# A change to a kernel

A Trainium2 kernel in raw Bass. Each change is traced through the code before it is run; then its result is given, and at the end why.

## The inputs

From the reference program:

~~~python
kernel_name = 'mk_conv_preact_d2_conv_nhwc256_51bfb6'
~~~

The reference program's inputs, by name, type and shape:

~~~text
x: float32 [2, 128, 256, 256]
L0_conv_w_in: float32 [768, 256]
L0_conv_b_in: float32 [768]
L0_conv_w_out: float32 [256, 256]
L0_conv_b_out: float32 [256]
L1_conv_w_f1: float32 [128, 128]
L1_conv_b_f1: float32 [128]
L1_conv_w_f2: float32 [64, 128]
L1_conv_b_f2: float32 [64]
L1_conv_w_v: float32 [128, 128]
L1_conv_b_v: float32 [128]
~~~

## The kernel

This version passes the check below. Parts that the changes do not touch are left out, as marked.

~~~python
import numpy as np
import concourse.bass as bass
from concourse import mybir
from contextlib import ExitStack
def preact_attention_warp_kernel(nc, x, w_in_t, b_in_cols, b_in_v, w_out_t, b_out_rows,
                                 w_f1_t, b_f1_col, w_f2_t, b_f2_rows, w_v_t, b_v_rows,
                                 grid_blocks, window_origins, strip_base, strip_shift, out):
    f32 = mybir.dt.float32
    i32 = mybir.dt.int32
    ALU = mybir.AluOpType
    ACT = mybir.ActivationFunctionType
    X = mybir.AxisListType.X
    ds = bass.ds
    B, T, F, C = x.shape
    P = 128
    NF, NC_ = F // P, C // P
    HEADS, BAND = 4, 16
    D = C // HEADS
    SCALE = float(D) ** -0.5
    WIN = P + 2 * BAND
    WLO = [0, F - WIN]
# ... lines 22 to 24 left out
    H, W = F, C
    WH = 32
    CI = T // WH
    ENTRY = 4 * CI
    TH = 8
# ... lines 30 to 33 left out
    TR = 4
    TCH = H // TR
    UR, UC = 16, 32
    BR = P // UC
    UB = UR // BR
# ... lines 39 to 45 stand in the diff
    MARGIN = 16
    XE, YE = W + XW, H + YT
    VR = 16
    NGH = UB * (WH - WW)
    NFB = UB * WW
    PAIRS = UNITS // 2
    PART = 65535 // (16 * NGH)
    PARTS = -(-PAIRS // PART)
    x1 = nc.dram_tensor("x1_scratch", [B, T, F, C], f32).ap()
    tables = [[nc.dram_tensor(f"neighbour_table_{b}_{j}", [H * W * TH, ENTRY], f32).ap()
               for j in range(TABLES)] for b in range(B)]
    windows = [nc.dram_tensor(f"window_table_{b}", [WW, XE, YE * CI], f32).ap() for b in range(B)]
    bf16 = mybir.dt.bfloat16
    ctx = ExitStack()
    with ctx:
        def sb(name, shape, dt=f32):
            return ctx.enter_context(nc.sbuf_tensor(name, shape, dt))
        def sem(name):
            return ctx.enter_context(nc.semaphore(name))
        def shared(name, words):
            space = sb(name, [P, words])
            def layout():
                at = [0]
                def take(shape):
                    n = int(np.prod(shape[1:]))
                    at[0] += n
                    assert at[0] <= words, (name, at[0])
                    flat = space[:, at[0] - n:at[0]]
                    names = "abcde"[:len(shape) - 1]
                    if len(names) == 1:
                        return flat
                    return flat.rearrange(f"p ({' '.join(names)}) -> p {' '.join(names)}",
                                          **dict(zip(names, shape[1:])))
# ... lines 79 to 85 stand in the diff
        wout = sb("wout", [P, NC_, C])
        bqk = sb("bqk", [P, 6])
        bv_in = sb("bv_in", [P, C])
        bo = sb("bo", [P, C])
# ... lines 90 to 95 left out
        ident = sb("ident", [P, P])
# ... lines 97 to 101 left out
        shift = sb("shift", [P, TX])
# ... lines 103 to 130 left out
        PSTEP = F + WLO[1]
# ... lines 132 to 142 left out
        w_in = sb("w_in", [P, 2, UR, UC])
        w_u = warp_space([P, UR, UC])
# ... lines 145 to 149 left out
        x_bias = sb("x_bias", [P, NP])
        x_bias_t = sb("x_bias_t", [P, 2, NP])
        SHP = [P, UB, WH, 2]
        pos = warp_space(SHP)
# ... lines 154 to 156 left out
        over = warp_space(SHP)
# ... lines 158 to 160 left out
        outside = sb("outside", [P, 2, UB, WW], i32)
        out_f = sb("out_f", [P, UB, WW])
        any_out = sb("any_out", [P, 1])
        flag = sb("flag", [1, 2], i32)
        idx_f = sb("idx_f", [P, UB, WH])
        idx = sb("idx", [P, 2, UB, WH], i32)
# ... lines 167 to 178 stand in the diff
        bank += [pair_bank[k // 2][:, k % 2, :] for k in range(4)]
        bank += [ctx.enter_context(nc.psum_tensor(f"bank{k}", [P, 512], f32)) for k in (6, 7)]
        consts_loaded = sem("consts_loaded")
        consts_built = sem("consts_built")
# ... lines 183 to 218 left out
        table_stored = [sem(f"table_stored{k}") for k in range(TR)]
        table_chain = sem("table_chain")
        table_begin_chain = sem("table_begin_chain")
        grid_chain = sem("grid_chain")
# ... lines 223 to 228 stand in the diff
        hmid_ready = sem("hmid_ready")
        flow_done = sem("flow_done")
        mean_ready = sem("mean_ready")
        mean_done = sem("mean_done")
# ... lines 233 to 241 left out
        xrep_done = sem("xrep_done")
        hx_ready = sem("hx_ready")
        act_chain = sem("act_chain")
        window_done = sem("window_done")
        prod_ready = sem("prod_ready")
        reduced = sem("reduced")
        gathered = [[[sem(f"gathered{b}_{part}_{k}") for k in range(2)] for part in range(PARTS)] for b in range(B)]
# ... lines 249 to 253 left out
        warped_ready = sem("warped_ready")
        warped_t = sem("warped_t")
        y_ready = sem("y_ready")
        y_stored = [sem(f"y_stored{k}") for k in range(2)]
# ... lines 258 to 265 stand in the diff
        def scores_of(h, w):
            z = h // 2 * 2 + w
            k, at = (3 + h % 2, z * WIN) if z < 3 else (5, h % 2 * WIN)
            return bank[k][:, at:at + WIN]
        def wait(eng, s, value):
            if not (isinstance(value, int) and value <= 0):
                eng.wait_ge(s, value)
        class Chain:
            def __init__(self, eng, s, base):
                self.eng, self.s, self.base, self.n = eng, s, base, 0
            def link(self, ins):
# ... lines 277 to 284 stand in the diff
                    stats_body(2 * b, i)
                stats_end(2 * b)
                att_loads(b)
                front(b, 0, 0)
                step(b, 0, 0), step(b, 0, 1)
                with eng.Fori(1, T // 2 - 1) as i:
# ... lines 291 to 305 left out
                table_end(b)
                warp_begin(b)
                warp_unit(b, 0, 0, 0), warp_unit(b, 0, 1, 0)
                for part, lo, hi in parts(1, PAIRS - 1):
# ... lines 310 to 315 stand in the diff
                if a < z:
                    yield part, a, z
        def tile_at(c):
            return c // TX, c % TX
        def stats_source(s):
            src = (x if s % 2 == 0 else x1)[s // 2]
# ... lines 322 to 324 left out
        def _(sp):
            for dst, src in ((win, w_in_t.rearrange("(k p) o -> p k o", p=P)),
# ... lines 327 to 331 left out
                sp.dma_start(dst.ap(), src).then_inc(consts_loaded, 16)
            def stats_body(s, i):
                src = stats_source(s)
                if s % 2 and isinstance(i, int) and i == 0:
                    for k in range(2):
                        sp.wait_ge(x1_stored[k], 16 * (T // 2) * (s // 2 + 1))
                for k in range(2):
                    wait(sp, rows_read, s * SCH + 2 * i + k - 1)
                    sp.dma_start(rows_in[:, k], src[:, ds((2 * i + k) * SR, SR), :]).then_inc(rows_loaded[k], 16)
            def load_x(b, t, k):
                sp.dma_start(x_in[:, k], x[b, t].rearrange("(q p) c -> p q c", p=P)).then_inc(x_loaded[k], 16)
            def att_loads(b):
                wait(sp, x1_ready, b * T)
                load_x(b, 0, 0)
                load_x(b, 1, 1)
            def step(b, pair, k, last=False):
                t = 2 * pair + k
                sp.wait_ge(x1_ready, b * T + t + 1)
                sp.dma_start(x1[b, t].rearrange("(q p) c -> p q c", p=P), x1_out[:, k]).then_inc(x1_stored[k], 16)
                if not (isinstance(t, int) and t + 2 >= T):
                    load_x(b, t + 2, k)
            def load_t(b, c, k):
                sp.dma_start(t_in[:, k], x1[b, :, ds(c * TR, TR), :]).then_inc(t_loaded[k], 16)
# ... lines 355 to 364 left out
            def store_entry(b, row, k):
                sp.wait_ge(entry_ready, b * H + row + 1)
                for j in range(TABLES):
                    dst = tables[b][j].rearrange("(y q p h) e -> y p q (h e)", y=H, p=P, h=TH)
                    run = TH * ENTRY
                    sp.dma_start(dst[row], entries[:, k, :, j * run:(j + 1) * run]).then_inc(table_stored[k], 16)
            def table_chunk(b, group, j, k):
# ... lines 372 to 378 left out
                if not (isinstance(c, int) and c + 2 >= TCH):
                    sp.wait_ge(t_u_ready, b * TCH + c + 1)
                    load_t(b, c + 2, k)
            def table_end(b):
                store_entry(b, H - 1, TR - 1)
            def store_windows(b, group):
                sp.wait_ge(vrows_ready, (b * (H // VR) + group + 1) * VR)
                n = 0
                for x0, q, np_ in ((0, 0, P), (P, 1, P), (W, 0, XW)):
                    for below in (0, H):
# ... lines 389 to 391 left out
                        dst = windows[b].rearrange("h x y -> x h y")[x0:x0 + np_, :, ds((group * VR + below) * CI, rows * CI)]
                        sp.dma_start(dst, vrows[0:np_, q].rearrange("p h y c -> p h (y c)")[:, :, 0:rows * CI]
                                     ).then_inc(vrows_stored, 16)
            def load_w(b, c, k):
                ty, tx = tile_at(c)
                sp.dma_start(w_in[:, k], x1[b, :, ds(ty * UR, UR), ds(tx * UC, UC)]).then_inc(w_loaded[k], 16)
            def load_windows(b, c, k):
                ty, tx = tile_at(c)
                wait(sp, window_done, (b * UNITS + c - 1) * UB * CH)
                sp.sem_inc(windows_begun, 1)
                with sp.Fori(0, NP) as j:
                    for a in range(2):
                        cx = sp.value_load(centre_i[0:1, ds(2 * j + a, 1), 0])
                        cy = sp.value_load(centre_i[0:1, ds(2 * j + a, 1), 1])
# ... lines 406 to 415 stand in the diff
                sp.wait_ge(centre_ready, b + 1)
                load_windows(b, 0, 0)
            def warp_unit(b, pair, k, part, last=False):
# ... lines 419 to 434 stand in the diff
            for k in range(TR):
                sp.wait_ge(table_stored[k], 16 * TABLES * (H // TR) * B)
        @block.gpsimd
        def _(pool):
            chain = Chain(pool, pool_chain, 0)
            chain.link(pool.memset(ident[:, :], 0.0))
            pool.affine_select(out=ident[:, :], in_=ident[:, :], compare_op=ALU.not_equal, fill=1.0,
                               base=0, pattern=[[-1, P]], channel_multiplier=1).then_inc(consts_built, 1)
# ... lines 443 to 462 left out
            def unit(b, pair, k, part):
                m = b * UNITS + 2 * pair + k
                pool.wait_ge(idx_ready, m + 1)
                wait(pool, warped_ready, m - 1)
# ... lines 467 to 497 left out
        def _(dve):
# ... lines 499 to 586 left out
            def table_begin(b):
# ... lines 588 to 594 left out
                dve.tensor_copy(t_u0[:, W:W + 1], t_u0[:, 0:1]).then_inc(t_u0_ready, 1)
                table_norm(b, 0, 0)
            def table_norm(b, pair, k):
# ... lines 598 to 601 left out
                wait(dve, value_done, b * (H + 1) + c * TR - TR)
                ch.link(normalise(ch, t_u[:, k, :, 0:W], t_in[:, k], 2 * b + 1, [P, TR, W]))
                dve.tensor_copy(t_u[:, k, :, W:W + 1], t_u[:, k, :, 0:1]).then_inc(t_u_ready, 1)
            def table_chunk(b, group, j, k):
# ... lines 606 to 611 left out
                for r in range(TR):
                    row = c * TR + r
                    dve.wait_ge(value_done, b * (H + 1) + row + 1)
                    wait(dve, table_stored[r], 16 * TABLES * (b * TCH + c))
                    table_top(r, r)
            def table_top(k, slot_bank):
                for q in range(2):
                    src = bank[2 + slot_bank][:, q * 2 * T:(q + 1) * 2 * T].rearrange("p (s h c) -> p h s c", s=2, c=CI)
                    dst = entries[:, k, q, :].rearrange("p (h e) -> p h e", e=ENTRY)[:, :, 0:2 * CI]
                    last = dve.tensor_tensor(dst.rearrange("p h (s c) -> p h s c", c=CI), src,
# ... lines 622 to 624 left out
            def table_end(b):
# ... lines 626 to 628 left out
            def normalised(b, k, tx):
                mean = mean_c[2 * b + 1][:, ds(tx * UC, UC)].unsqueeze(1).to_broadcast([P, UR, UC])
                rstd = rstd_c[2 * b + 1][:, ds(tx * UC, UC)].unsqueeze(1).to_broadcast([P, UR, UC])
                return mean, rstd
            def find_centres(b):
# ... lines 634 to 639 stand in the diff
                dve.wait_ge(hmid_ready, b * (UNITS + 1) + 1)
                ch.link(dve.tensor_reduce(mean_hmid[:, :], hmid2[0][:, :], X, ALU.add))
                dve.tensor_scalar(mean_rep[:, :], mean_hmid[:, :].to_broadcast([P, P]), 1.0 / (UB * P), None, ALU.mult
# ... lines 643 to 651 left out
                for a in range(2):
                    rows = slice(XW * a, XW * (a + 1))
                    part = lambda t: t[rows, 0:WW, 0].rearrange("p (j a) -> p j a", a=2)[:, :, a]
                    bias = bf2[rows, 0:2 * WW].rearrange("p (j a d) -> p j a d", a=2, d=2)[:, :, a, 0]
# ... lines 656 to 660 left out
            def prep(b, pair, k):
                c = 2 * pair + k
                ty, tx = tile_at(c)
                m = b * UNITS + c
# ... lines 665 to 733 stand in the diff
            def tile_origin(c, u):
# ... lines 735 to 770 stand in the diff
                        ins = dve.tensor_tensor(four[:, u * n:(u + 1) * n].rearrange("p h (n c) -> p (h n) c", c=CI),
                                                near[:, k, u, lo:hi].rearrange("p h (n c) -> p (h n) c", c=CI),
                                                wts[:, k, u, lo:hi].rearrange("p h y x -> p (h y x)").unsqueeze(2)
                                                .to_broadcast([P, n * 4, CI]), ALU.mult)
                    ch.link(ins)
                    for u in range(UB):
                        ins = dve.tensor_reduce(dst[:, u, lo:hi, :],
                                                four[:, u * n:(u + 1) * n].rearrange("p h (n c) -> p h c n", c=CI),
                                                X, ALU.add)
                    if lo:
                        ch.link(ins)
                    else:
                        ins.then_inc(reduced_all, 1)
# ... lines 784 to 799 stand in the diff
            pe.wait_ge(consts_built, N_BUILT)
            def nothing(*a, **k):
                pass
# ... lines 803 to 807 left out
            def front(b, pair, k):
                n = b * T + 2 * pair + k
                pe.wait_ge(x_loaded[k], 16 * (b * (T // 2) + pair + 1))
                wait(pe, x1_ready, n - 1)
# ... lines 812 to 829 left out
            def step(b, pair, k, last=False):
# ... lines 831 to 856 left out
                for h in range(HEADS):
# ... lines 858 to 863 left out
                    if h % 2:
                        ins.then_inc(att_done, 1)
                pe.wait_ge(att_ready, 2 * (n + 1))
                for q in range(NF):
                    for c in range(NC_):
                        ins = nc.tensor.matmul(bank[0][:, q * C:(q + 1) * C], att_t[:, c, q * P:(q + 1) * P],
                                               wout[:, c, :], start=(c == 0), stop=(c == NC_ - 1))
                ins.then_inc(y_done, 1)
            def values(rows, k):
                for q in range(2):
                    for s in range(2):
                        at = (2 * q + s) * T
                        ins = nc.tensor.matmul(bank[2 + k][:, at:at + T], rows[:, q * P + s:q * P + s + P],
                                               wv[:, :], start=True, stop=True)
                ins.then_inc(value_done, 1)
            def table_chunk(b, group, j, k):
# ... lines 880 to 882 left out
                for r in range(TR):
                    wait(pe, top_ready, b * (H + 1) + c * TR + r - TR + 1)
                    values(t_u[:, k, r, :], r)
            def table_end(b):
# ... lines 887 to 893 left out
            def find_centres(b):
                if b:
                    pe.wait_ge(flag_ready, b * UNITS)
                hidden(mean_ready, 2 * b + 1)
# ... lines 898 to 915 stand in the diff
                nc.tensor.matmul(bank[q % 2][:, 0:CP * P], ones_rows[:, :],
                                 base_rows[:, :, :].rearrange("p j n -> p (j n)"), start=True, stop=False)
                for j in range(CP):
                    ins = nc.tensor.matmul(bank[q % 2][:, j * P:(j + 1) * P], wrep[:, g * CP + j, :],
                                           hmid2[k][:, u * P:(u + 1) * P], start=False, stop=j == CP - 1)
                ins.then_inc(xrep_done, 1)
            def window_part(n, q, k):
                u, g = q // CH, q % CH
# ... lines 924 to 944 stand in the diff
                for q in range(UB * CH):
# ... lines 946 to 958 stand in the diff
            def nothing(*a, **k):
                pass
            def stats_end(s):
                act.wait_ge(var_ready, s + 1)
                nc.scalar.activation(g_rstd[:, :], g_rstd[:, :], ACT.Sqrt).then_inc(std_ready, 1)
            def normalise(b, t):
                n = b * T + t
                act.wait_ge(xt_done, n + 1)
                wait(act, v_done, n)
                wait(act, qk_done, 4 * n)
                if isinstance(t, int) and t == 0:
                    act.wait_ge(stats_ready, 2 * b + 1)
                for c in range(NC_):
                    nc.scalar.activation(xn[:, c, :], bank[0][:, c * F:(c + 1) * F], ACT.Identity,
                                         bias=att_shift[:, b, c:c + 1], scale=att_scale[:, b, c:c + 1]
                                         ).then_inc(xn_ready, 1)
            def biases(b, t):
                n = b * T + t
                for j in range(4):
                    act.wait_ge(qk_done, 4 * n + j // 2 * 2 + 2)
                    nc.scalar.activation(qk[:, j, :], bank[2][:, j % 2 * F:(j % 2 + 1) * F], ACT.Identity,
                                         bias=bqk[:, j:j + 1], scale=1.0).then_inc(qk_ready, 1)
# ... lines 981 to 983 left out
            def exps(n, h):
# ... lines 985 to 988 left out
                ins.then_inc(exp_done, 1)
            def step(b, pair, k, last=False):
# ... lines 991 to 1005 left out
                for c in range(NC_):
                    nc.scalar.copy(att_t[:, c, :], bank[1][:, c * F:(c + 1) * F]).then_inc(att_ready, 1)
            def stores_before(group):
                return 3 * group + 3 * (min(group, AGAIN) if isinstance(group, int) else AGAIN)
            def lower(b, row, k):
                act.wait_ge(top_ready, b * (H + 1) + row + 1)
                src = entries[:, k].rearrange("p q (h e) -> p (q h) e", e=ENTRY)[:, :, 0:2 * CI]
                dst = entries[:, (k - 1) % TR].rearrange("p q (h e) -> p (q h) e", e=ENTRY)[:, :, 2 * CI:]
                nc.scalar.copy(dst, src).then_inc(entry_ready, 1)
            def table_chunk(b, group, j, k):
                pair = 2 * group + j
                c = 2 * pair + k
                for r in range(TR):
# ... lines 1019 to 1022 left out
                    if j == 0 and k == 0 and r == 0:
                        wait(act, vrows_stored, 16 * (b * N_VSTORES + stores_before(group)))
                    slot = (2 * j + k) * TR + r
                    for q in range(2):
                        src = entries[:, r, q].rearrange("p (h e) -> p h e", e=ENTRY)[:, 0:WW, 0:CI]
                        ins = nc.scalar.copy(vrows[:, q, :, slot, :], src)
                    ins.then_inc(vrows_ready, 1)
            def table_end(b):
                lower(b, H, 0)
            def relu_hidden(n, k):
                act.wait_ge(hmid_done, n)
                nc.scalar.activation(hmid2[k][:, :], bank[6][:, :], ACT.Relu, bias=bf1[:, 0:1], scale=1.0
                                     ).then_inc(hmid_ready, 1)
            def hat_y(b, c, k):
                m = b * UNITS + c
                act.wait_ge(hy_diff, m + 1)
                both = hy[:, k].rearrange("p u e -> p (u e)")
# ... lines 1040 to 1072 stand in the diff
    n, ur, uc, p = 256, 16, 32, 128
    br, ub, tx = p // uc, ur * uc // p, n // uc
    pix = lambda i: i * (n / (n - 1)) - 0.5
    pixel = np.arange(p)
    grid = np.zeros((p, n * n // p, 2), np.float32)
# ... lines 1078 to 1083 left out
            origin[:, c * ub + u] = x0 - 16, y0 - 16
    strips = np.broadcast_to((np.arange(tx) * uc / (n - 1)).astype(np.float32), (p, tx)).copy()
    base = (pix(pixel % uc) / (n / 2)).astype(np.float32)
    parts, left = [], base
# ... lines 1088 to 1094 stand in the diff
    import numpy as np
    import concourse.bacc as _bacc
    from concourse import mybir as _mybir
    from concourse.bass_utils import run_bass_kernel_spmd as _run
    a = {k: np.asarray(v) for k, v in inputs.items()}
    P = 128
# ... lines 1101 to 1123 left out
~~~

## The check

Each version is built for the chip and then run in the instruction-level simulator with its race detector on. The run must end, and the outputs must be finite and agree with the reference within bounds. A version can fail by a data race, a semaphore race, a deadlock, NaN or inf, wrong values, a read of memory that it has not written, or a refusal by the build. The simulator fills memory that was never written with NaN and refuses most reads of bytes that still belong to an earlier tile.

## Change 1, to the kernel above

~~~diff
--- before.py
+++ after.py
@@ -39,7 +39,7 @@
     TX = W // UC
     UNITS = (H // UR) * TX
     WW = 24
-    NP, CP = WW // 2, 3
+    NP, CP = WW // 2, 2
     CH = NP // CP
     XW, YW = 64, UC + 4
     YT = YW + UR - BR
@@ -79,7 +79,7 @@
                 return take
             return layout
         space_a = shared("space_a", 2 * SR * C + SCH * GROUPS * 6)
-        space_b = shared("space_b", 10240)
+        space_b = shared("space_b", 12288)
         stats_space, rows_space, hats_space = space_a(), space_a(), space_a()
         att_space, vrows_space, warp_space = space_b(), space_b(), space_b()
         win = sb("win", [P, NC_, 3 * C])
@@ -167,12 +167,12 @@
         wts = sb("wts", [P, 2, UB, WH, 2, 2])
         hy = hats_space([P, 2, UB, WW * YW])
         hx = sb("hx", [P, 2, CP, P])
-        win_v = warp_space([P, 2, NP, YT * CI])
+        win_v = warp_space([P, 2, NP, 2, YT * CI])
         near = sb("near", [P, 2, UB, WH, ENTRY])
         prod = hats_space([P, 2, 2 * CP * YW * CI])
         gprod = hats_space([P, UB * WW, ENTRY])
         gout = warp_space([P, UB, WW, CI])
-        warped = sb("warped", [P, UB, WH, CI])
+        warped = sb("warped", [P, 2, UB, WH, CI])
         y_out = sb("y_out", [P, 2, UR * UC])
         bank = [ctx.enter_context(nc.psum_tensor(f"bank{k}", [P, 512], f32)) for k in (0, 1)]
         pair_bank = [ctx.enter_context(nc.psum_tensor(f"banks{k}", [P, 2, 512], f32)) for k in (2, 4)]
@@ -223,6 +223,7 @@
         vrows_ready = sem("vrows_ready")
         vrows_stored = sem("vrows_stored")
         w_loaded = [sem(f"w_loaded{k}") for k in range(2)]
+        res_loaded = [sem(f"res_loaded{k}") for k in range(2)]
         v_loaded = [sem(f"v_loaded{k}") for k in range(2)]
         w_u_ready = sem("w_u_ready")
         hmid_done = sem("hmid_done")
@@ -258,8 +259,9 @@
         warp_chain = sem("warp_chain")
         combine_chain = sem("combine_chain")
         reduced_all = sem("reduced_all")
-        CENTRE_LINKS = 11
+        CENTRE_LINKS = 12
         CENTRE_MAX = 2.0 ** 20
+        HIDDEN_AT, FINISH_AT, FLOW_AT, HATS_AT = 2, 3, 5, 19
         AGAIN = -(-YT // VR)
         N_VSTORES = 3 * (H // VR) + 3 * AGAIN
         ATT_LINKS, TABLE_LINKS, PREP_LINKS, COMBINE_LINKS, STATS_LINKS = 9, 2, 22, 3, (9, 5)
@@ -277,8 +279,13 @@
                 self.n += 1
                 ins.then_inc(self.s, 1)
                 self.eng.wait_ge(self.s, self.base + self.n)
+            def later(self, ins):
+                self.n += 1
+                ins.then_inc(self.s, 1)
+                yield
+                self.eng.wait_ge(self.s, self.base + self.n)
         def schedule(eng, stats_body, stats_end, front, step, att_loads, table_begin, table_chunk,
-                     table_end, warp_begin, warp_unit):
+                     table_end, warp_begin, warp_unit, warp_end):
             for b in range(B):
                 stats_body(2 * b, 0)
                 with eng.Fori(1, SCH // 2) as i:
@@ -310,6 +317,7 @@
                     with eng.Fori(lo, hi) as i:
                         warp_unit(b, i, 0, part), warp_unit(b, i, 1, part)
                 warp_unit(b, PAIRS - 1, 0, PARTS - 1), warp_unit(b, PAIRS - 1, 1, PARTS - 1, last=True)
+                warp_end(b)
         def parts(lo, hi):
             for part in range(PARTS):
                 a, z = max(lo, part * PART), min(hi, (part + 1) * PART)
@@ -406,10 +414,25 @@
                         xs = (cx + (tx * UC + W - MARGIN)) & (W - 1)
                         ys = (cy + (ty * UR + H - MARGIN)) & (H - 1)
                         src = windows[b][ds(2 * j + a, 1), ds(xs, XW), ds(ys * CI, YT * CI)]
-                        sp.dma_start(win_v[XW * a:XW * (a + 1), k, ds(j, 1), :].rearrange("p a y -> p (a y)"),
+                        sp.dma_start(win_v[XW * a:XW * (a + 1), k, ds(j, 1), a, :].rearrange("p a y -> p (a y)"),
                                      src.rearrange("a x y -> (a x) y")).then_inc(v_loaded[k], 16)
+            def load_residual(b, c, k):
+                ty, tx = tile_at(c)
+                sp.dma_start(y_out[:, k].rearrange("p (r c) -> p r c", c=UC),
+                             x1[b, :, ds(ty * UR, UR), ds(tx * UC, UC)]).then_inc(res_loaded[k], 16)
+            def store_tile(b, pair, k):
+                c = 2 * pair + k
+                ty, tx = tile_at(c)
+                sp.wait_ge(y_ready, b * UNITS + c + 1)
+                sp.dma_start(out[b, :, ds(ty * UR, UR), ds(tx * UC, UC)],
+                             y_out[:, k].rearrange("p (r c) -> p r c", c=UC)).then_inc(y_stored[k], 16)
+                if not (isinstance(c, int) and c + 2 >= UNITS):
+                    sp.wait_ge(y_stored[k], 16 * (b * PAIRS + pair + 1))
+                    load_residual(b, c + 2, k)
             def warp_begin(b):
-                wait(sp, y_ready, b * UNITS)
+                for k in range(2):
+                    wait(sp, y_stored[k], 16 * b * PAIRS)
+                    load_residual(b, k, k)
                 load_w(b, 0, 0)
                 load_w(b, 1, 1)
                 sp.wait_ge(vrows_stored, 16 * (b + 1) * N_VSTORES)
@@ -419,16 +442,17 @@
                 c = 2 * pair + k
                 if not last:
                     load_windows(b, c + 1, 1 - k)
-                sp.wait_ge(y_ready, b * UNITS + c + 1)
-                ty, tx = tile_at(c)
-                sp.dma_start(out[b, :, ds(ty * UR, UR), ds(tx * UC, UC)],
-                             y_out[:, k].rearrange("p (r c) -> p r c", c=UC)).then_inc(y_stored[k], 16)
                 if not (isinstance(c, int) and c + 2 >= UNITS):
+                    sp.wait_ge(w_u_ready, b * UNITS + c + 1)
                     load_w(b, c + 2, k)
+                if not (isinstance(c, int) and c == 0):
+                    store_tile(b, pair - 1 + k, 1 - k)
+            def warp_end(b):
+                store_tile(b, PAIRS - 1, 1)
             def nothing(*a, **k):
                 pass
             schedule(sp, stats_body, nothing, nothing, step, att_loads, table_begin, table_chunk,
-                     table_end, warp_begin, warp_unit)
+                     table_end, warp_begin, warp_unit, warp_end)
             for k in range(2):
                 sp.wait_ge(y_stored[k], 16 * (UNITS // 2) * B)
                 sp.wait_ge(x1_stored[k], 16 * (T // 2) * B)
@@ -634,6 +658,7 @@
                 ch = Chain(dve, centre_chain, b * CENTRE_LINKS)
                 dve.wait_ge(w_loaded[0], 16 * (b * PAIRS + 1))
                 dve.wait_ge(vrows_stored, 16 * (b + 1) * N_VSTORES)
+                ch.link(dve.memset(win_v[:, :, :, :, :].rearrange("p k j a y -> p (k j a y)"), 0.0))
                 mean, rstd = normalised(b, 0, 0)
                 ch.link(dve.tensor_tensor(w_u[:, :, :], w_in[:, 0], mean, ALU.subtract))
                 dve.tensor_tensor(w_u[:, :, :], w_u[:, :, :], rstd, ALU.mult).then_inc(mean_ready, 1)
@@ -665,69 +690,76 @@
                 ch = Chain(dve, warp_chain, m * PREP_LINKS)
                 dve.wait_ge(w_loaded[k], 16 * (b * PAIRS + pair + 1))
                 mean, rstd = normalised(b, k, tx)
-                ch.link(dve.tensor_tensor(w_u[:, :, :], w_in[:, k], mean, ALU.subtract))
+                yield from ch.later(dve.tensor_tensor(w_u[:, :, :], w_in[:, k], mean, ALU.subtract))
                 dve.tensor_tensor(w_u[:, :, :], w_u[:, :, :], rstd, ALU.mult).then_inc(w_u_ready, 1)
-                ch.link(dve.tensor_scalar(x_bias_t[:, k, :], x_bias[:, :], shift[:, ds(tx, 1)], None, ALU.add))
+                yield
+                yield from ch.later(dve.tensor_scalar(x_bias_t[:, k, :], x_bias[:, :], shift[:, ds(tx, 1)], None, ALU.add))
                 dve.wait_ge(flow_done, m + 1)
                 flat = "p u h d -> p (u h d)"
-                ch.link(dve.tensor_tensor(pos[:, :, :, :].rearrange("p u h d -> p u (h d)"),
+                yield from ch.later(dve.tensor_tensor(pos[:, :, :, :].rearrange("p u h d -> p u (h d)"),
                                           bank[6][:, 0:UB * 2 * WH].rearrange("p (u e) -> p u e", u=UB),
                                           bf2[:, :].unsqueeze(1).to_broadcast([P, UB, 2 * WH]), ALU.add))
                 pf = pos[:, :, :, :].rearrange(flat)
-                ch.link(dve.tensor_scalar(pf, pf, W / 2.0, None, ALU.mult))
+                yield from ch.later(dve.tensor_scalar(pf, pf, W / 2.0, None, ALU.mult))
                 for d in range(2):
                     last = dve.tensor_tensor(pos[:, :, :, d], pos[:, :, :, d],
                                              grid[:, ds(c * UB, UB), d].unsqueeze(2).to_broadcast([P, UB, WH]),
                                              ALU.add)
-                ch.link(last)
+                yield from ch.later(last)
                 for d in range(2):
                     last = dve.tensor_tensor(rel[:, :, :, d], pos[:, :, 0:WW, d],
                                              centre[:, 0:WW, d].unsqueeze(1).to_broadcast([P, UB, WW]), ALU.subtract)
-                ch.link(last)
+                yield from ch.later(last)
                 first = far_off[:, :, :, :]
                 for u in range(UB):
                     last = dve.tensor_tensor(rel[:, u], rel[:, u],
                                              tile_origin(c, u).to_broadcast([P, WW, 2]), ALU.subtract)
-                ch.link(last)
+                yield from ch.later(last)
                 wait(dve, reduced, (m - 1) * UB * CH)
                 for u in range(UB):
+                    if u:
+                        yield
                     last = dve.tensor_tensor(hy[:, k, u, :].rearrange("p (h y) -> p h y", y=YW),
                                              rel[:, u, :, 1].unsqueeze(2).to_broadcast([P, WW, YW]),
                                              row_no[:, :].unsqueeze(1).to_broadcast([P, WW, YW]), ALU.subtract)
                 last.then_inc(hy_diff, 1)
+                yield
                 for u in range(UB):
                     last = dve.tensor_tensor(first[:, u], rel[:, u],
                                              half_window[:, :].unsqueeze(1).to_broadcast([P, WW, 2]), ALU.subtract)
-                ch.link(last)
+                yield from ch.later(last)
                 ff = first.rearrange(flat)
-                ch.link(dve.scalar_tensor_tensor(ff, ff, -1.0, ff, ALU.mult, ALU.max))
+                yield from ch.later(dve.scalar_tensor_tensor(ff, ff, -1.0, ff, ALU.mult, ALU.max))
                 for u in range(UB):
                     last = dve.tensor_tensor(first[:, u], first[:, u],
                                              half_window[:, :].unsqueeze(1).to_broadcast([P, WW, 2]), ALU.is_ge)
-                ch.link(last)
-                ch.link(dve.tensor_tensor(out_f[:, :, :], first[:, :, :, 0], first[:, :, :, 1], ALU.max))
+                yield from ch.later(last)
+                yield from ch.later(dve.tensor_tensor(out_f[:, :, :], first[:, :, :, 0], first[:, :, :, 1], ALU.max))
                 dve.tensor_copy(outside[:, k], out_f[:, :, :])
                 dve.tensor_reduce(any_out[:, :], out_f[:, :, :].rearrange("p u h -> p (u h)"), X, ALU.add
                                   ).then_inc(outside_ready, 1)
+                yield
                 ii, fl, ov, fr, cm = (t[:, :, :, :].rearrange(flat) for t in (pos_i, flo, over, frac, comp))
-                ch.link(dve.tensor_copy(ii, pf))
-                ch.link(dve.tensor_copy(fl, ii))
-                ch.link(dve.tensor_tensor(ov, fl, pf, ALU.is_gt))
-                ch.link(dve.tensor_tensor(fl, fl, ov, ALU.subtract))
-                ch.link(dve.tensor_tensor(fr, pf, fl, ALU.subtract))
-                ch.link(dve.tensor_copy(ii, fl))
-                ch.link(dve.tensor_scalar(ii, ii, W - 1, None, ALU.bitwise_and))
-                ch.link(dve.tensor_copy(ov, ii))
-                ch.link(dve.scalar_tensor_tensor(idx_f[:, :, :], over[:, :, :, 0], float(TH),
+                yield from ch.later(dve.tensor_copy(ii, pf))
+                yield from ch.later(dve.tensor_copy(fl, ii))
+                yield from ch.later(dve.tensor_tensor(ov, fl, pf, ALU.is_gt))
+                yield from ch.later(dve.tensor_tensor(fl, fl, ov, ALU.subtract))
+                yield from ch.later(dve.tensor_tensor(fr, pf, fl, ALU.subtract))
+                yield from ch.later(dve.tensor_copy(ii, fl))
+                yield from ch.later(dve.tensor_scalar(ii, ii, W - 1, None, ALU.bitwise_and))
+                yield from ch.later(dve.tensor_copy(ov, ii))
+                yield from ch.later(dve.scalar_tensor_tensor(idx_f[:, :, :], over[:, :, :, 0], float(TH),
                                                  head_no[:, :].unsqueeze(1).to_broadcast([P, UB, WH]),
                                                  ALU.mult, ALU.add))
-                ch.link(dve.scalar_tensor_tensor(idx_f[:, :, :], over[:, :, :, 1], float(W * TH),
+                yield from ch.later(dve.scalar_tensor_tensor(idx_f[:, :, :], over[:, :, :, 1], float(W * TH),
                                                  idx_f[:, :, :], ALU.mult, ALU.add))
-                ch.link(dve.tensor_scalar(cm, fr, -1.0, 1.0, ALU.mult, ALU.add))
+                yield from ch.later(dve.tensor_scalar(cm, fr, -1.0, 1.0, ALU.mult, ALU.add))
                 for dy, wy in enumerate((comp, frac)):
                     for dx, wx in enumerate((comp, frac)):
+                        yield
                         dve.tensor_tensor(wts[:, k, :, :, dy, dx], wy[:, :, :, 1], wx[:, :, :, 0], ALU.mult)
                 dve.tensor_copy(idx[:, k], idx_f[:, :, :]).then_inc(idx_ready, 1)
+                yield
                 dve.wait_ge(counted, m + 1)
                 dve.tensor_copy(flag[0:1, k:k + 1], bank[6][0:1, 256:257]).then_inc(flag_ready, 1)
                 assert ch.n == PREP_LINKS, ch.n
@@ -735,36 +767,44 @@
                 return origin[:, ds(c * UB + u, 1), :]
             def warp_begin(b):
                 find_centres(b)
-                prep(b, 0, 0)
+                for _ in prep(b, 0, 0):
+                    pass
+            def finish(b, pair, k):
+                m = b * UNITS + 2 * pair + k
+                dve.wait_ge(warped_t, m + 1)
+                dve.wait_ge(res_loaded[k], 16 * (b * PAIRS + pair + 1))
+                dve.tensor_tensor(y_out[:, k], bank[7][:, :], y_out[:, k], ALU.add).then_inc(y_ready, 1)
+            def warp_end(b):
+                finish(b, PAIRS - 1, 1)
             def warp_unit(b, pair, k, part, last=False):
                 c = 2 * pair + k
                 m = b * UNITS + c
-                if not last:
-                    prep(b, pair + k, 1 - k)
+                steps = iter(()) if last else prep(b, pair + k, 1 - k)
                 dve.wait_ge(hy_ready, m + 1)
                 for q in range(UB * CH):
                     u, g = q // CH, q % CH
                     n = m * UB * CH + q
                     dve.wait_ge(window_done, n + 1)
-                    wide = CP * YW
-                    hats = hy[:, k, u, g * 2 * wide:(g + 1) * 2 * wide].rearrange("p (j a y) -> p a j y", a=2, y=YW)
-                    for a in range(2):
-                        ins = dve.tensor_tensor(
-                            prod[:, q % 2, a * wide * CI:(a + 1) * wide * CI].rearrange("p (j y c) -> p j y c", y=YW, c=CI),
-                            pair_bank[q % 2][:, a, 0:wide * CI].rearrange("p (j y c) -> p j y c", y=YW, c=CI),
-                            hats[:, a].unsqueeze(3).to_broadcast([P, CP, YW, CI]), ALU.mult)
-                    ins.then_inc(prod_ready, 1)
+                    heads = slice(g * 2 * CP, (g + 1) * 2 * CP)
+                    hats = hy[:, k, u, heads.start * YW:heads.stop * YW].rearrange("p (j y) -> p j y", j=CP)
+                    dve.tensor_tensor(prod[:, q % 2, :].rearrange("p (j y c) -> p j y c", j=CP, c=CI),
+                                      pair_bank[q % 2][:, :, 0:2 * YW * CI].rearrange("p j (y c) -> p j y c", c=CI),
+                                      hats.unsqueeze(3).to_broadcast([P, CP, 2 * YW, CI]), ALU.mult
+                                      ).then_inc(prod_ready, 1)
+                    for _ in range(1 if q < HIDDEN_AT + 3 else 3):
+                        next(steps, None)
                     dve.wait_ge(prod_ready, n + 1)
-                    for a in range(2):
-                        ins = dve.tensor_reduce(
-                            warped[:, u, g * 2 * CP:(g + 1) * 2 * CP, :].rearrange("p (j a) c -> p a j c", a=2)[:, a],
-                            prod[:, q % 2, a * wide * CI:(a + 1) * wide * CI]
-                            .rearrange("p (j y c) -> p j c y", y=YW, c=CI), X, ALU.add)
-                    ins.then_inc(reduced, 1)
+                    dve.tensor_reduce(warped[:, k, u, heads, :],
+                                      prod[:, q % 2, :].rearrange("p (h y c) -> p h c y", y=YW, c=CI), X, ALU.add
+                                      ).then_inc(reduced, 1)
+                    if q == FINISH_AT + 3 and not (isinstance(c, int) and c == 0):
+                        finish(b, pair - 1 + k, 1 - k)
+                for _ in steps:
+                    pass
                 ch = Chain(dve, combine_chain, m * COMBINE_LINKS)
                 dve.wait_ge(gathered[b][part][k], 16 * NGH * (pair - part * PART + 1))
                 dve.wait_ge(unit_fetched, m + 1)
-                for lo, hi, dst in ((WW, WH, warped), (0, WW, gout)):
+                for lo, hi, dst in ((WW, WH, warped[:, k]), (0, WW, gout)):
                     n = hi - lo
                     four = gprod[:, 0:UB * n, :]
                     for u in range(UB):
@@ -784,16 +824,12 @@
                         dve.wait_ge(reduced_all, m + 1)
                         dve.sem_inc(merge_begun, 1)
                 for u in range(UB):
-                    ins = dve.copy_predicated(warped[:, u, 0:WW, :],
+                    ins = dve.copy_predicated(warped[:, k, u, 0:WW, :],
                                               outside[:, k, u].unsqueeze(2).to_broadcast([P, WW, CI]), gout[:, u])
                 ins.then_inc(warped_ready, 1)
-                dve.wait_ge(warped_t, m + 1)
-                wait(dve, y_stored[k], 16 * (b * PAIRS + pair))
-                dve.tensor_tensor(y_out[:, k], bank[7][:, :], w_in[:, k].rearrange("p r c -> p (r c)"), ALU.add
-                                  ).then_inc(y_ready, 1)
                 assert ch.n == COMBINE_LINKS, ch.n
             schedule(dve, stats_body, stats_end, front, step, nothing, table_begin, table_chunk,
-                     table_end, warp_begin, warp_unit)
+                     table_end, warp_begin, warp_unit, warp_end)
         @block.tensor
         def _(pe):
             pe.wait_ge(consts_loaded, N_LOADED)
@@ -898,18 +934,29 @@
                 pe.wait_ge(mean_ready, 2 * b + 2)
                 nc.tensor.matmul(bank[6][:, 0:2 * WH], mean_rep[:, :], wf2[:, :], start=True, stop=True
                                  ).then_inc(mean_done, 1)
-            def prep(b, c, k):
+            def hidden_layer(b, c):
                 m = b * UNITS + c
                 wait(pe, flag_ready, m)
                 hidden(w_u_ready, m + 1)
+            def flow(b, c, k):
+                m = b * UNITS + c
                 pe.wait_ge(hmid_ready, m + b + 2)
                 for u in range(UB):
                     ins = nc.tensor.matmul(bank[6][:, u * 2 * WH:(u + 1) * 2 * WH], hmid2[k][:, u * P:(u + 1) * P],
                                            wf2[:, :], start=True, stop=True)
                 ins.then_inc(flow_done, 1)
+            def count_outside(b, c):
+                m = b * UNITS + c
                 pe.wait_ge(outside_ready, m + 1)
                 nc.tensor.matmul(bank[6][0:1, 256:257], any_out[:, :], ones_col[:, :], start=True, stop=True
                                  ).then_inc(counted, 1)
+            def transposes(b, c, k):
+                m = b * UNITS + c
+                pe.wait_ge(warped_ready, m + 1)
+                for u in range(UB):
+                    ins = nc.tensor.transpose(bank[7][:, u * P:(u + 1) * P],
+                                              warped[:, k, u].rearrange("p h c -> p (h c)"), ident[:, :])
+                ins.then_inc(warped_t, 1)
             def x_part(n, q, k):
                 u, g = q // CH, q % CH
                 wait(pe, hx_ready, n - 1)
@@ -924,21 +971,19 @@
                 pe.wait_ge(hx_ready, n + 1)
                 wait(pe, prod_ready, n - 1)
                 for j in range(CP):
-                    for a in range(2):
-                        ins = nc.tensor.matmul(pair_bank[q % 2][:, a, j * YW * CI:(j + 1) * YW * CI],
-                                               hx[XW * a:XW * (a + 1), q % 2, j, :],
-                                               win_v[XW * a:XW * (a + 1), k, g * CP + j,
-                                                     u * BR * CI:u * BR * CI + YW * CI],
-                                               start=True, stop=True)
+                    ins = nc.tensor.matmul(pair_bank[q % 2][:, j, 0:2 * YW * CI].rearrange("p (a y) -> p a y", a=2),
+                                           hx[:, q % 2, j, :],
+                                           win_v[:, k, g * CP + j, :, u * BR * CI:u * BR * CI + YW * CI],
+                                           start=True, stop=True)
                 ins.then_inc(window_done, 1)
             def warp_begin(b):
                 find_centres(b)
-                prep(b, 0, 0)
+                hidden_layer(b, 0)
+                flow(b, 0, 0)
+                count_outside(b, 0)
             def warp_unit(b, pair, k, part, last=False):
                 c = 2 * pair + k
                 m = b * UNITS + c
-                if not last:
-                    prep(b, c + 1, 1 - k)
                 pe.wait_ge(v_loaded[k], 16 * WW * (b * PAIRS + pair + 1))
                 n = m * UB * CH
                 x_part(n, 0, k)
@@ -946,13 +991,18 @@
                     if q + 1 < UB * CH:
                         x_part(n + q + 1, q + 1, k)
                     window_part(n + q, q, k)
-                pe.wait_ge(warped_ready, m + 1)
-                for u in range(UB):
-                    ins = nc.tensor.transpose(bank[7][:, u * P:(u + 1) * P],
-                                              warped[:, u].rearrange("p h c -> p (h c)"), ident[:, :])
-                ins.then_inc(warped_t, 1)
+                    if q == HIDDEN_AT and not last:
+                        hidden_layer(b, c + 1)
+                    if q == FINISH_AT and not (isinstance(c, int) and c == 0):
+                        transposes(b, c - 1, 1 - k)
+                    if q == FLOW_AT and not last:
+                        flow(b, c + 1, 1 - k)
+                if not last:
+                    count_outside(b, c + 1)
+            def warp_end(b):
+                transposes(b, UNITS - 1, 1)
             schedule(pe, nothing, stats_end, front, step, nothing, nothing, table_chunk, table_end,
-                     warp_begin, warp_unit)
+                     warp_begin, warp_unit, warp_end)
         @block.scalar
         def _(act):
             act.wait_ge(consts_loaded, N_LOADED)
@@ -1040,33 +1090,35 @@
                 nc.scalar.activation(both, both, ACT.Abs).then_inc(hy_chain, 1)
                 act.wait_ge(hy_chain, m + 1)
                 nc.scalar.activation(both, both, ACT.Relu, bias=1.0, scale=-1.0).then_inc(hy_ready, 1)
-            def prep(b, c, k):
-                relu_hidden(b * (UNITS + 1) + c + 2, k)
-                hat_y(b, c, k)
             def warp_begin(b):
                 relu_hidden(b * (UNITS + 1) + 1, 0)
                 act.wait_ge(mean_ready, 2 * b + 2)
-                prep(b, 0, 0)
+                relu_hidden(b * (UNITS + 1) + 2, 0)
+                hat_y(b, 0, 0)
+            def hat_x(b, c, k, q):
+                n = (b * UNITS + c) * UB * CH + q
+                g = q % CH
+                act.wait_ge(xrep_done, n + 1)
+                wait(act, window_done, n - 1)
+                for j in range(CP):
+                    ins = nc.scalar.activation(hx[:, q % 2, j, :], bank[q % 2][:, j * P:(j + 1) * P], ACT.Abs,
+                                               bias=x_bias_t[:, k, g * CP + j:g * CP + j + 1], scale=W / 2.0)
+                ins.then_inc(act_chain, 1)
+                act.wait_ge(act_chain, n + 1)
+                both = hx[:, q % 2].rearrange("p j n -> p (j n)")
+                nc.scalar.activation(both, both, ACT.Relu, bias=1.0, scale=-1.0).then_inc(hx_ready, 1)
             def warp_unit(b, pair, k, part, last=False):
                 c = 2 * pair + k
-                m = b * UNITS + c
-                if not last:
-                    prep(b, c + 1, 1 - k)
                 for q in range(UB * CH):
-                    n = m * UB * CH + q
-                    g = q % CH
-                    act.wait_ge(xrep_done, n + 1)
-                    wait(act, window_done, n - 1)
-                    for j in range(CP):
-                        ins = nc.scalar.activation(hx[:, q % 2, j, :], bank[q % 2][:, j * P:(j + 1) * P], ACT.Abs,
-                                                   bias=x_bias_t[:, k, g * CP + j:g * CP + j + 1], scale=W / 2.0)
-                    ins.then_inc(act_chain, 1)
-                    act.wait_ge(act_chain, n + 1)
-                    nc.scalar.activation(hx[:, q % 2].rearrange("p j n -> p (j n)"),
-                                         hx[:, q % 2].rearrange("p j n -> p (j n)"), ACT.Relu, bias=1.0, scale=-1.0
-                                         ).then_inc(hx_ready, 1)
+                    hat_x(b, c, k, q)
+                    if q == FLOW_AT - 1 and not last:
+                        relu_hidden(b * (UNITS + 1) + c + 3, 1 - k)
+                    if q == HATS_AT and not last:
+                        hat_y(b, c + 1, 1 - k)
+            def warp_end(b):
+                pass
             schedule(act, nothing, stats_end, front, step, nothing, nothing, table_chunk, table_end,
-                     warp_begin, warp_unit)
+                     warp_begin, warp_unit, warp_end)
 def warp_geometry():
     import numpy as np
     import ml_dtypes
@@ -1088,7 +1140,7 @@
     for _ in range(3):
         parts.append(left.astype(ml_dtypes.bfloat16))
         left = left - parts[-1].astype(np.float32)
-    strip = np.stack([np.broadcast_to(v, (3, p)) for v in parts])
+    strip = np.stack([np.broadcast_to(v, (2, p)) for v in parts])
     return {"grid_blocks": grid, "window_origins": origin, "strip_base": np.ascontiguousarray(strip),
             "strip_shift": strips}
 def kernel(**inputs):
~~~

### Trace

1. Hunks in order.
- CP goes 3→2, so CH goes 4→6; space_b goes 10240→12288 words.
- win_v gains an `a` axis and warped gains slot k.
- res_loaded is new. CENTRE_LINKS goes 11→12. HIDDEN_AT, FINISH_AT, FLOW_AT, HATS_AT = 2, 3, 5, 19.
- Chain.later incs, yields, then waits; schedule gains warp_end.
- SP: windows land in `a` columns, the residual is loaded into y_out, and tile stores come one unit late.
- DVE: memset of win_v; prep becomes a generator; new finish; product and reduce are single instructions; prep steps are pulled inside the q loop.
- PE: prep is split into hidden_layer, flow and count_outside; transposes are deferred; one window matmul per j over 128 rows.
- ACT: relu_hidden and hat_y move into the q loop.
- The strip shrinks to 2 copies.

2. Sizes. `values` fills one bank with 4·T columns, so T=128, CI=4 and ENTRY=16. BR=4, UB=4, NP=12, YW=36, YT=48, and UB*CH = 24 trips of q. win_v is 2·12·2·192 = 9216 words. The visible warp-space tiles add w_u 512, pos and over 256 each, and gout 384. The other tiles are left out, but at pos-like sizes they fit in 12288. The whole SBUF total cannot be formed.

3. Operands of the window matmul. The output is `pair_bank[q % 2][:, j, 0:2 * YW * CI]`, 288 fp32 in one bank, below the 512 limit. The moving operand is [128, 2, 144]. Rows 0–63 of column a=1 and rows 64–127 of a=0 are never loaded by DMA; who writes them? `dve.memset(win_v...)` in find_centres does, linked, and SP loads only after `sp.wait_ge(centre_ready, b + 1)`. The off-half rows add zero, so the sum equals the old half contraction. Closed.

4. Head order. Product columns are j, then a, then y, then c. Hats run over heads g·4 to g·4+4, each of 36, viewed as j=2 by 72, which gives head 2j+a. The reduce view `(h y c)` gives h=4, written to warped heads g·4..g·4+3. At g=5 these are heads 20–23, inside WW=24. The values are right.

5. Residual and stores. store_tile at unit c handles c−1: k=0 gives 2·pair−1, k=1 gives 2·pair. The residual for tile c+1 goes into the slot just stored, after `sp.wait_ge(y_stored[k], ...)`. At pair=63, k=0 it stores 125 and loads 127; at k=1 it stores 126 and loads nothing; warp_end stores 127. DVE's finish waits on warped_t and res_loaded first. w_in[k] is reloaded after w_u_ready of unit c, which follows its only read. Consistent.

6. First trips of unit c=0 (b=0, m=0), with DVE holding steps = prep(0, 0, 1) for m=1. For q=0..4 the loop `for _ in range(1 if q < HIDDEN_AT + 3 else 3)` pulls one step, afterwards three. Pull 1 issues the subtract. Pull 2 issues the multiply and w_u_ready (q=1). Pull 3 issues x_bias_t. Pull 4 (q=3) meets `dve.wait_ge(flow_done, m + 1)`. Can PE supply it? flow sits after window_part(5), which waits for prod_ready ≥ 4, that is products 0..3. Product 3 is issued before pull 4. hidden_layer after q=2 needs w_u_ready, issued at q=1, and flag_ready ≥ 1 from warp_begin. ACT's relu_hidden follows hat_x(4), and hat_x(5) needs only window_done ≥ 4. flow runs and this wait is met.

7. Yields of prep, to place the remaining waits. 1: subtract. 2: after w_u_ready. 3: x_bias_t. 4–8: pos, scale, grid add, rel, tile origin. 9–11: `if u: yield` for u=1,2,3. 12: after hy_diff. 13–16: first, abs, is_ge, out_f. 17: after outside_ready. 18–28: eleven later calls. 29–32: four wts yields. 33: after idx_ready. Links: 1+1+5+4+11 = 22, which matches PREP_LINKS. Pull 34 therefore begins with `dve.wait_ge(counted, m + 1)`.

8. Which q makes pull 34? Pulls after q=4 are 5, after q=5 8, after q=7 14 (hy_diff is out by then, ahead of ACT's hat_y at 19), after q=13 5+9·3 = 32. Trip q=14 makes pulls 33, 34 and 35. Pull 34 waits for counted ≥ 2 in unit 0. At that point DVE has issued product 14 (prod_ready at most 15). Product 15 lies behind the wait on the same queue, and Vector is strict FIFO in the Trainium skill's ScalarE/VectorE queue statement (the PSUM page).

9. Where does PE raise counted to 2? warp_begin's `count_outside(b, 0)` gives 1. In warp_unit, `if not last: count_outside(b, c + 1)` is indented at the level of the `for q` loop, so it comes after window_part(23). No other printed line increments counted. window_part has `wait(pe, prod_ready, n - 1)`: q=16 needs 15, which product 14 supplies. q=17 needs prod_ready ≥ 16, that is product 15.

10. Could PE pass by another route? PE's instruction stream is in order for waits and matmuls, and count_outside is behind trips 17..23. window_part(23) alone needs products through 21, while DVE stops at product 14. Other engines cannot break it: prod_ready comes only from DVE's product instruction and counted only from PE. The cycle is DVE waits counted → PE waits prod_ready → DVE. Moving a pull by a miscounted yield or two would not help, since 56 pulls are made by the end of q=21, against 33 yields.

11. Remaining places. finish is skipped at c=0, so unit 0 has no bank 7 dependence. The bank 6 order (hidden, relu, flow, pos read, count) is carried by hmid_done, hmid_ready, flow_done and outside_ready. hy slot reuse is held by the reduced wait. No race shows earlier in unit 0. base_rows is declared in omitted lines, but the strip of (3, 2, 128) matches CP=2.

12. Weighing. The SBUF total is the only open build risk, and nothing printed shows it exceeded. The stop in step 9 is certain on every schedule, in the first warp unit of the first batch, before any output tile is stored. The forecast is a deadlock: DVE at q=14 waiting on counted, PE at window_part(17) waiting on prod_ready.

Verdict before the run: it deadlocks (chance of passing: 3 in 100).

### Result

The version deadlocked.

~~~text
DeadlockException: Deadlock detected!
simulate(): machine quiescent with 35 timeline(s) still parked — deadlock:
  core 0 I-1037: parked on SemWait { wait: SyncWait { sync_type: semaphore, id: 175, ant_name: Some("window_done"), wait_mode: sem_ge_imm, wait_value: Some(24), wait_reg: None }, receive_overhead_ns: 0 }
  core 0 I-15167: parked on SemWait { wait: SyncWait { sync_type: semaphore, id: 176, ant_name: Some("prod_ready"), wait_mode: sem_ge_imm, wait_value: Some(16), wait_reg: None }, receive_overhead_ns: 29 }
  core 0 I-19552: parked on SemWait { wait: SyncWait { sync_type: semaphore, id: 172, ant_name: Some("xrep_done"), wait_mode: sem_ge_imm, wait_value: Some(20), wait_reg: None }, receive_overhead_ns: 4 }
  core 0 I-3762: parked on SemWait { wait: SyncWait { sync_type: semaphore, id: 168, ant_name: Some("flag_ready"), wait_mode: sem_ge_imm, wait_value: Some(2), wait_reg: None }, receive_overhead_ns: 8 }
  core 0 I-8909: parked on SemWait { wait: SyncWait { sync_type: semaphore, id: 167, ant_name: Some("counted"), wait_mode: sem_ge_imm, wait_value: Some(2), wait_reg: None }, receive_overhead_ns: 7 }
[cut]
~~~

## Trying a fix

Steps 8 to 10 found it: I-8909 is the Vector queue waiting for `counted` 2 at q=14, and I-15167 is PE in `window_part` at q=17 waiting for `prod_ready` 16. `count_outside` needs a place after q=8, where `outside_ready` is issued, and by q=16.

~~~diff
--- before.py
+++ after.py
@@ -262,5 +262,5 @@
         CENTRE_LINKS = 12
         CENTRE_MAX = 2.0 ** 20
-        HIDDEN_AT, FINISH_AT, FLOW_AT, HATS_AT = 2, 3, 5, 19
+        HIDDEN_AT, FINISH_AT, FLOW_AT, COUNT_AT, HATS_AT = 2, 3, 5, 12, 19
         AGAIN = -(-YT // VR)
         N_VSTORES = 3 * (H // VR) + 3 * AGAIN
@@ -998,6 +998,6 @@
                     if q == FLOW_AT and not last:
                         flow(b, c + 1, 1 - k)
-                if not last:
-                    count_outside(b, c + 1)
+                    if q == COUNT_AT and not last:
+                        count_outside(b, c + 1)
             def warp_end(b):
                 transposes(b, UNITS - 1, 1)
~~~

After window_part(12) PE has needed products only through 10. `outside_ready` comes in trip 8, so `counted` arrives without product 15 and pull 34 at q=14 passes. Bank 6 stays ordered: the count follows the read of `pos`, and the next `hidden_layer` waits for `flag_ready`. The other placements, 2, 3, 5 and 19, meet their producers earlier. The build has already passed; a race or wrong value hidden behind the stop, perhaps in left-out lines, is the remaining risk. Chance of passing: 86 in 100.

The patched version passed the check.

The pass confirms the cause and that placing `count_outside` after `window_part` at q=12 cures the deadlock; the patched version was not run on a chip. It keeps the interleaving. PE now passes its wait for `outside_ready` there, before its later windows. The placement still relies on the pull count: a longer `prep` could deliver `outside_ready` too late. By the printed code, moving the Vector wait for `counted` behind all products of the unit would also break this cycle.

## Why change 1 failed

Each engine meets its waits in program order, so an increment has to be issued before its engine needs anything that the waiting engine has still to issue. This follows from the code. The original kernel ran `prep` whole before the windows on both engines, so the next unit's count came before every product wait of the current unit. A chip would hang too (not run); the Trainium skill's page on debugging hangs names unsatisfiable semaphore waits as a cause.

The trace in hindsight. The forecast was right, by the true cause. Steps 7 to 10 decided it, and their counts hold.

Step 6 is false in "hat_x(5) needs only window_done ≥ 4": `act.wait_ge(xrep_done, n + 1)` also asks for 6, which x_part(5) supplies. Step 5 is false in "its only read": for tile 0, `find_centres` also reads `w_in[:, 0]`, earlier and linked.

Step 2 guessed the sizes of left-out tiles. The failing version built and ran to the deadlock, and the patched version passed, which settles the space doubt and the acceptance of the new operands by build and simulator. No second fault showed.

To carry over. When a prologue is turned into steps pulled inside another loop, number the pulls and find the trip at which each semaphore wait is met. Then check that the other engine issues the increment before it needs, directly or through a third engine, anything that the waiting engine issues only behind that wait.
